# Routing of the last token tile: overflow homes settled one tile early, slot products of that tile moved to the Vector engine, and a paced start for the late expert-weight split

A Trainium2 kernel in raw Bass, reviewed for correctness before it was run.

## The reference

~~~python
import numpy as np
import jax
import jax.numpy as jnp
def _softmax(x, axis=-1):
    return jax.nn.softmax(x, axis=axis)
def _gelu(x):
    return jax.nn.gelu(x, approximate=True)
def _silu(x):
    return jax.nn.silu(x)
def _sigmoid(x):
    return jax.nn.sigmoid(x)
def _layernorm(x, axis=-1, eps=1e-05):
    m = jnp.mean(x, axis=axis, keepdims=True)
    v = jnp.var(x, axis=axis, keepdims=True)
    return (x - m) / jnp.sqrt(v + eps)
def _scatter_add(tgt, idx, src, axis=0):
    return tgt.at[idx].add(src)
def _segment_sum(src, seg, n):
    return jax.ops.segment_sum(src, seg, n)
kernel_name = 'mk_seq_preln_d1_jaxref_r4_e4cb5b'
def setup_inputs(seed: int=0):
    np.random.seed(seed)
    _w = jnp.asarray
    def _L0_attn_setup():
        import jax, jax.numpy as jnp
        import numpy as np
        LN_EPS = 1e-05
        WKV_EPS = 1e-08
        def _layernorm(x, g, b):
            mu = jnp.mean(x, axis=-1, keepdims=True)
            var = jnp.mean((x - mu) ** 2, axis=-1, keepdims=True)
            return (x - mu) * jax.lax.rsqrt(var + LN_EPS) * g + b
        def _time_mix(xn, Wr, Ww, Wk, Wv, Wo, time_decay):
            r = jax.nn.sigmoid(jnp.einsum('bsd,ed->bse', xn, Wr))
            w = -jnp.exp(jnp.einsum('bsd,ed->bse', xn, Ww))
            k = jnp.einsum('bsd,ed->bse', xn, Wk)
            v = jnp.einsum('bsd,ed->bse', xn, Wv)
            ewk = jnp.exp(w + k)
            decay = jnp.exp(time_decay)
            def step(carry, inp):
                num, den = carry
                e, vt = inp
                num = decay * num + e * vt
                den = decay * den + e
                wkv = num / (den + WKV_EPS)
                return ((num, den), wkv)
            B, S, D = xn.shape
            init = (jnp.zeros((B, D), xn.dtype), jnp.zeros((B, D), xn.dtype))
            (num_f, den_f), wkv = jax.lax.scan(step, init, (jnp.swapaxes(ewk, 0, 1), jnp.swapaxes(v, 0, 1)))
            wkv = jnp.swapaxes(wkv, 0, 1)
            out = jnp.einsum('bsd,ed->bse', r * wkv, Wo)
            final_state = jnp.stack([num_f, den_f], axis=1)
            return (out, final_state)
        def _channel_mix(xn, Wkey, Wval, Wrec):
            k = jnp.einsum('bsd,fd->bsf', xn, Wkey)
            k = jnp.square(jax.nn.relu(k))
            v = jnp.einsum('bsf,df->bsd', k, Wval)
            r = jax.nn.sigmoid(jnp.einsum('bsd,ed->bse', xn, Wrec))
            return r * v
        def _reference_tuple_inner(x, ln1_g, ln1_b, ln2_g, ln2_b, Wr, Ww, Wk, Wv, Wo, time_decay, time_first, Wkey, Wval, Wrec):
            tm, new_state = _time_mix(_layernorm(x, ln1_g, ln1_b), Wr, Ww, Wk, Wv, Wo, time_decay)
            x = x + tm
            x = x + _channel_mix(_layernorm(x, ln2_g, ln2_b), Wkey, Wval, Wrec)
            return (x, new_state)
        key = jax.random.key(seed)
        ks = jax.random.split(key, 16)
        B, S, D, F = (4, 512, 256, 1024)
        xavier_d = float(np.sqrt(6.0 / (D + D)))
        xavier_df = float(np.sqrt(6.0 / (D + F)))
        u = lambda k, sh, s: jax.random.uniform(k, sh, jnp.float32, -s, s)
        return {'x': jax.random.normal(ks[0], (B, S, D), jnp.float32), 'ln1_g': jnp.ones((D,), jnp.float32), 'ln1_b': jnp.zeros((D,), jnp.float32), 'ln2_g': jnp.ones((D,), jnp.float32), 'ln2_b': jnp.zeros((D,), jnp.float32), 'Wr': u(ks[1], (D, D), xavier_d), 'Ww': u(ks[2], (D, D), xavier_d), 'Wk': u(ks[3], (D, D), xavier_d), 'Wv': u(ks[4], (D, D), xavier_d), 'Wo': u(ks[5], (D, D), xavier_d), 'time_decay': jax.random.uniform(ks[6], (D,), jnp.float32, -1.0, 0.0), 'time_first': jax.random.uniform(ks[7], (D,), jnp.float32, -1.0, 1.0), 'Wkey': u(ks[8], (F, D), xavier_df), 'Wval': u(ks[9], (D, F), xavier_df), 'Wrec': u(ks[10], (D, D), xavier_d)}
    _L0_attn_in = _L0_attn_setup()
    def _L0_ffn_setup():
        import jax, jax.numpy as jnp
        import numpy as np
        DMODEL = 256
        N_EXPERTS = 32
        EXPERT_SIZE = 128
        N_HEADS = 4
        WEIGHT_SCALE = 1.0
        key = jax.random.key(seed)
        k0, k1, k2, k3 = jax.random.split(key, 4)
        x = jax.random.normal(k0, (2, 512, DMODEL), dtype=jnp.float32)
        expert_sel = jax.random.normal(k1, (N_EXPERTS, DMODEL), dtype=jnp.float32) * DMODEL ** (-0.5)
        keys = jax.random.normal(k2, (N_EXPERTS, DMODEL, EXPERT_SIZE), dtype=jnp.float32) * DMODEL ** (-0.5)
        values = jax.random.normal(k3, (N_EXPERTS, EXPERT_SIZE, DMODEL), dtype=jnp.float32) * (N_EXPERTS * EXPERT_SIZE) ** (-0.5)
        return {'x': x, 'expert_sel': expert_sel, 'keys': keys, 'values': values}
    _L0_ffn_in = _L0_ffn_setup()
    _d = {'L0_attn_x': _L0_attn_in['x'], 'L0_attn_ln1_g': _L0_attn_in['ln1_g'], 'L0_attn_ln1_b': _L0_attn_in['ln1_b'], 'L0_attn_ln2_g': _L0_attn_in['ln2_g'], 'L0_attn_ln2_b': _L0_attn_in['ln2_b'], 'L0_attn_Wr': _L0_attn_in['Wr'], 'L0_attn_Ww': _L0_attn_in['Ww'], 'L0_attn_Wk': _L0_attn_in['Wk'], 'L0_attn_Wv': _L0_attn_in['Wv'], 'L0_attn_Wo': _L0_attn_in['Wo'], 'L0_attn_time_decay': _L0_attn_in['time_decay'], 'L0_attn_time_first': _L0_attn_in['time_first'], 'L0_attn_Wkey': _L0_attn_in['Wkey'], 'L0_attn_Wval': _L0_attn_in['Wval'], 'L0_attn_Wrec': _L0_attn_in['Wrec'], 'L0_ffn_expert_sel': _L0_ffn_in['expert_sel'], 'L0_ffn_keys': _L0_ffn_in['keys'], 'L0_ffn_values': _L0_ffn_in['values']}
    _x0 = _d['L0_attn_x']
    _d['L0_attn_x'] = jax.random.normal(jax.random.fold_in(jax.random.key(seed), 1), (8, 1024, 256), dtype=_x0.dtype)
    del _x0
    return _d
def reference(L0_attn_x, L0_attn_ln1_g, L0_attn_ln1_b, L0_attn_ln2_g, L0_attn_ln2_b, L0_attn_Wr, L0_attn_Ww, L0_attn_Wk, L0_attn_Wv, L0_attn_Wo, L0_attn_time_decay, L0_attn_time_first, L0_attn_Wkey, L0_attn_Wval, L0_attn_Wrec, L0_ffn_expert_sel, L0_ffn_keys, L0_ffn_values):
    def _L0_attn_ref(x, ln1_g, ln1_b, ln2_g, ln2_b, Wr, Ww, Wk, Wv, Wo, time_decay, time_first, Wkey, Wval, Wrec):
        import jax, jax.numpy as jnp
        import numpy as np
        LN_EPS = 1e-05
        WKV_EPS = 1e-08
        def _layernorm(x, g, b):
            mu = jnp.mean(x, axis=-1, keepdims=True)
            var = jnp.mean((x - mu) ** 2, axis=-1, keepdims=True)
            return (x - mu) * jax.lax.rsqrt(var + LN_EPS) * g + b
        def _time_mix(xn, Wr, Ww, Wk, Wv, Wo, time_decay):
            r = jax.nn.sigmoid(jnp.einsum('bsd,ed->bse', xn, Wr))
            w = -jnp.exp(jnp.einsum('bsd,ed->bse', xn, Ww))
            k = jnp.einsum('bsd,ed->bse', xn, Wk)
            v = jnp.einsum('bsd,ed->bse', xn, Wv)
            ewk = jnp.exp(w + k)
            decay = jnp.exp(time_decay)
            def step(carry, inp):
                num, den = carry
                e, vt = inp
                num = decay * num + e * vt
                den = decay * den + e
                wkv = num / (den + WKV_EPS)
                return ((num, den), wkv)
            B, S, D = xn.shape
            init = (jnp.zeros((B, D), xn.dtype), jnp.zeros((B, D), xn.dtype))
            (num_f, den_f), wkv = jax.lax.scan(step, init, (jnp.swapaxes(ewk, 0, 1), jnp.swapaxes(v, 0, 1)))
            wkv = jnp.swapaxes(wkv, 0, 1)
            out = jnp.einsum('bsd,ed->bse', r * wkv, Wo)
            final_state = jnp.stack([num_f, den_f], axis=1)
            return (out, final_state)
        def _channel_mix(xn, Wkey, Wval, Wrec):
            k = jnp.einsum('bsd,fd->bsf', xn, Wkey)
            k = jnp.square(jax.nn.relu(k))
            v = jnp.einsum('bsf,df->bsd', k, Wval)
            r = jax.nn.sigmoid(jnp.einsum('bsd,ed->bse', xn, Wrec))
            return r * v
        def _reference_tuple_inner(x, ln1_g, ln1_b, ln2_g, ln2_b, Wr, Ww, Wk, Wv, Wo, time_decay, time_first, Wkey, Wval, Wrec):
            tm, new_state = _time_mix(_layernorm(x, ln1_g, ln1_b), Wr, Ww, Wk, Wv, Wo, time_decay)
            x = x + tm
            x = x + _channel_mix(_layernorm(x, ln2_g, ln2_b), Wkey, Wval, Wrec)
            return (x, new_state)
        return _reference_tuple_inner(x, ln1_g, ln1_b, ln2_g, ln2_b, Wr, Ww, Wk, Wv, Wo, time_decay, time_first, Wkey, Wval, Wrec)[0]
    def _L0_ffn_ref(x, expert_sel, keys, values):
        import jax, jax.numpy as jnp
        import numpy as np
        DMODEL = 256
        N_EXPERTS = 32
        EXPERT_SIZE = 128
        N_HEADS = 4
        WEIGHT_SCALE = 1.0
        B, S, D = x.shape
        xt = x.reshape(-1, D)
        N = xt.shape[0]
        sel_logits = jnp.einsum('nd,ed->ne', xt, expert_sel)
        gates = jax.nn.sigmoid(sel_logits)
        sel_val, sel_idx = jax.lax.top_k(gates, N_HEADS)
        gate_full = jnp.zeros_like(gates).at[jnp.arange(N)[:, None], sel_idx].set(sel_val)
        scores = jax.nn.relu(jnp.einsum('nd,edf->nef', xt, keys))
        scores = scores * gate_full[:, :, None]
        out = jnp.einsum('nef,efv->nv', scores, values)
        return out.reshape(B, S, -1)
    x = L0_attn_x
    x = x + _L0_attn_ref(_layernorm(x, axis=-1), L0_attn_ln1_g, L0_attn_ln1_b, L0_attn_ln2_g, L0_attn_ln2_b, L0_attn_Wr, L0_attn_Ww, L0_attn_Wk, L0_attn_Wv, L0_attn_Wo, L0_attn_time_decay, L0_attn_time_first, L0_attn_Wkey, L0_attn_Wval, L0_attn_Wrec)
    x = x + _L0_ffn_ref(_layernorm(x, axis=-1), L0_ffn_expert_sel, L0_ffn_keys, L0_ffn_values)
    return x
_drawn_inputs = setup_inputs
def setup_inputs(seed=0):
    import zlib
    import numpy as np
    out = dict(_drawn_inputs(seed))
    spreads = {'L0_attn_ln1_g': (1.0, 0.2),
     'L0_attn_ln1_b': (0.0, 0.1),
     'L0_attn_ln2_g': (1.0, 0.2),
     'L0_attn_ln2_b': (0.0, 0.288)}
    factors = {}
    for name, (base, spread) in spreads.items():
        noise = np.random.default_rng([zlib.crc32(name.encode()), seed]).standard_normal(out[name].shape)
        drawn = base * np.exp(spread * noise) if base else spread * noise
        out[name] = jnp.asarray(drawn.astype(out[name].dtype))
    for name, factor in factors.items():
        out[name] = (out[name] * factor).astype(out[name].dtype)
    return out
~~~

## The kernel before

This version passed the check below.

Parts that the change does not touch are left out, as marked.

~~~python
from contextlib import ExitStack
import numpy as np
import concourse.bass as bass
from concourse import mybir
F32 = mybir.dt.float32
F32R = mybir.dt.float32r
BF16 = mybir.dt.bfloat16
U32 = mybir.dt.uint32
I32 = mybir.dt.int32
ALU = mybir.AluOpType
ACT = mybir.ActivationFunctionType
AX_X = mybir.AxisListType.X
P = 128
LN_EPS = 1e-5
WKV_EPS = 1e-8
B, S, D, F = 8, 1024, 256, 1024
E, DE, TOPK = 32, 128, 4
N = B * S
TILE = 512
NT = N // TILE
J = TILE // P
KD = D // P
KF = F // P
assert S == 2 * TILE and D == 256
ROW = D + TOPK
BLOCK = 256
SUB = BLOCK // P
MAIN = N - TILE
LIST = MAIN + BLOCK
OVERFLOW = E * LIST
EMPTY = OVERFLOW + TOPK * TILE
LIST_ROWS = EMPTY + BLOCK
assert (TOPK + 1) * (MAIN + 1) > N * TOPK
RING = 8
UNIT = P
UNITS = -(-((N * TOPK - E) // UNIT + E) // (SUB * RING)) * SUB * RING
NSTEPS = UNITS // SUB
NBLOCKS = UNITS
OUT_ROWS = N * TOPK
W = KD * DE + D
LOADS = 8
ROUND_FIRST, SPLIT_FIRST = 3, 4
FILLS = 4
RESID_PIECES = 4
RESID_PIECE = N // P // RESID_PIECES
PART = E // LOADS
SPACED = 2 * OUT_ROWS
C_IDENT, C_TRI, C_EXPERT, C_LIST, C_OUTROW, C_BLOCK = 0, 128, 256, 288, 320, 336
C_END = C_BLOCK + UNITS
def after(eng, sem, count):
    if isinstance(count, int) and count <= 0:
        return
    eng.wait_ge(sem, count)
def program(nc, x, w_time, w_out, w_rec, w_key, w_val, ln_params, decay_in, sel_in, expert_in,
            consts_in, out, lists, expert_rows, residual):
    with ExitStack() as whole:
        def sem(name):
            return whole.enter_context(nc.semaphore(name))
        def keep(name, shape, dt=F32):
            return whole.enter_context(nc.sbuf_tensor(name, shape, dt))
        consts = keep("consts", [P, C_END])
        gates = keep("gates", [P, N // P, TOPK])
        list_end = keep("list_end", [P, E])
        count = keep("count", [P, E])
        full = keep("full", [P, E])
        zeros = keep("zeros", [P, ROW])
        ones_bf = keep("ones_bf", [P, P], BF16)
        tri_bf = keep("tri_bf", [P, P], BF16)
        ident = consts[:, C_IDENT:C_IDENT + P]
        HALF = E * W * 4
        arena_at = -(-nc.sbuf_base // 32) * 32
        keep("arena", [P, 2, E * W])
        assert nc.sbuf_base == arena_at + 2 * HALF
        experts_w = nc.alloc_sbuf_tensor_at("experts_w", [P, 2, E, W], F32R, offset=arena_at)
        experts_raw = nc.alloc_sbuf_tensor_at("experts_raw", [P, E, W], F32, offset=arena_at + HALF)
# ... lines 76 to 82 left out
        resid = nc.alloc_sbuf_tensor_at("resid", [P, N // P, D], F32, offset=arena_at)
        assert N // P * D * 4 <= HALF
        resid_loaded = [sem(f"resid_loaded_{h}") for h in ("first", "rest")]
        with ExitStack() as experts:
            expert_phase(nc, experts, sem, locals())
        with ExitStack() as combine:
            combine_phase(nc, combine, sem, locals())
def mix_phase(nc, mix, sem, g):
    x, out = g["x"], g["out"]
    consts, gates, list_end, zeros = g["consts"], g["gates"], g["list_end"], g["zeros"]
    count, full = g["count"], g["full"]
    ones_bf, tri_bf, ident = g["ones_bf"], g["tri_bf"], g["ident"]
    residual, lists = g["residual"], g["lists"]
# ... lines 96 to 98 left out
    def sb(name, shape, dt=F32):
        return mix.enter_context(nc.sbuf_tensor(name, shape, dt))
# ... lines 101 to 113 left out
    LO_ROW, BIAS_ROWS = 32, P
# ... lines 115 to 131 left out
    ln = sb("ln", [P, 4, KD])
    loaded = {n: sem(f"loaded_{n}") for n in "consts t k v o r ln decay sel".split()}
    bias_done = sem("bias_done")
    folded = sem("folded")
# ... lines 136 to 139 left out
    KRING = 4
    x_sb = sb("x_sb", [P, 2, J, D])
    xn1 = shared(1, "xn1", [2, J, D], F32)
    ratio = sb("ratio", [P, 2, J])
    xn1t_hi, xn1t_lo = (shared(1, f"xn1t_{h}", [KD, TILE]) for h in ("hi", "lo"))
    th_r = shared(1, "th_r", [KD, TILE], F32)
    u = shared(1, "u", [KD, TILE], F32)
    den = shared(1, "den", [KD, TILE], F32)
    num = shared(1, "num", [KD, TILE], F32)
    carry = sb("carry", [P, 2, KD])
    y_hi, y_lo = (shared(1, f"y_{h}", [KD, TILE]) for h in ("hi", "lo"))
    xp = sb("xp", [P, 2, J, D])
    xn2 = shared(1, "xn2", [J, D], F32)
    xn2t_hi, xn2t_lo = (sb(f"xn2t_{h}", [P, KD, TILE], F32R) for h in ("hi", "lo"))
    kr = sb("kr", [P, KRING, TILE])
    ksq = sb("ksq", [P, KRING, TILE])
    k_hi, k_lo = (shared(0, f"k_{h}", [KF, TILE]) for h in ("hi", "lo"))
    th_c = sb("th_c", [P, J, D])
    rows = sb("rows", [P, 2, J, ROW])
    x3t = sb("x3t", [P, KD, TILE])
    stats = sb("stats", [P, 3, J, 6])
    mv = sb("mv", [P, 3, J, 2])
    rs = sb("rs", [P, 3, J])
    shift_n = sb("shift_n", [P, 3, J])
    minus_mean = sb("minus_mean", [P, 3, J])
    ln_a = sb("ln_a", [P, 3, J])
    ln_b = sb("ln_b", [P, J])
    ln_c = sb("ln_c", [P, J])
    ln_d = sb("ln_d", [P, J])
    eg = sb("eg", [P, J, E])
    gate = sb("gate", [P, J, E])
    top8 = sb("top8", [P, J, 8])
    top8_at = sb("top8_at", [P, J, 8], U32)
    chosen = sb("chosen", [P, J * TOPK, E])
    mask = sb("mask", [P, J, E], BF16)
    place = sb("place", [P, J, E])
    slot_f = sb("slot_f", [P, J * TOPK])
    slot = sb("slot", [P, 2, J * TOPK], U32)
    out_row = sb("out_row", [P, J, TOPK])
    expert = sb("expert", [P, J, TOPK])
    full_before = sb("full_before", [P, E])
    shift = sb("shift", [P, E])
    over = ksq[:, 3, 0:J * E].rearrange("p (j e) -> p j e", j=J)
    blocks_i = sb("blocks_i", [P, E], I32)
    blocks = sb("blocks", [P, E])
    upto = sb("upto", [P, E])
    diag = ksq[0:E, 2, 0:3 * E].rearrange("e (c f) -> e c f", c=3)
    column = sb("column", [E, 3])
    passed = sb("passed", [E, UNITS], BF16)
    spread = ksq[0:E, 1, 0:P].bitcast(BF16).rearrange("e (c f) -> e c f", c=2)
    pe_, pb, pf, pt = (kr[:, n, 0:UNITS] for n in range(KRING))
    pr = ksq[:, 0, 0:UNITS]
    ps = mix.enter_context(nc.psum_tensor("ps", [P, 8, 512], F32))
    TR, PR, VAL, MISC = 0, 2, 4, 6
    PLAN = PR
    def per(n):
        return [sem(s) for s in n.split()]
    x_loaded = per("x_loaded_even x_loaded_odd")
    x1_stored = per("x1_stored_even x1_stored_odd")
    scattered = per("scattered_even scattered_odd")
    t1_ready, proj_ready, o_ready, t2_ready, key_ready, t3_ready, logits_ready, rec_ready, val_ready, \
        rank_ready = per("t1_ready proj_ready o_ready t2_ready key_ready t3_ready logits_ready rec_ready "
                         "val_ready rank_ready")
    u_ready, thr_ready, e_ready, hi1_ready, yhi_ready, hi2_ready, kr_ready, ksq_ready, khi_ready, \
# ... lines 204 to 207 left out
    xn1_ready, xn1t_ready, ku_ready, ev_ready, den_ready, num_ready, carry_ready, rden_ready, \
        thn_ready, \
        y_ready, xp_ready, xn2_ready, xn2t_ready, klo_ready, cm_ready, x1_ready, x3_ready = per(
            "xn1_ready xn1t_ready ku_ready ev_ready den_ready num_ready carry_ready rden_ready "
            "thn_ready "
            "y_ready xp_ready xn2_ready xn2t_ready klo_ready cm_ready x1_ready x3_ready")
    route_step, mask_ready, rank_used, place_ready, slot_ready = per(
        "route_step mask_ready rank_used place_ready slot_ready")
    rs_ready = per("rs1_ready rs2_ready rs3_ready")
    ln_step = per("ln1_step ln2_step ln3_step")
    over_done, area_cleared, eg_exp = per("over_done area_cleared eg_exp")
    plan_step, plan_counts, filled, experts_rounded, experts_split = per(
        "plan_step plan_counts filled experts_rounded experts_split")
    experts_loaded = [sem(f"experts_loaded_{n}") for n in range(LOADS)]
    den2_ready, yprod_ready, xx_ready, placed_ready, scattered_q = per(
        "den2_ready yprod_ready xx_ready placed_ready scattered_q")
    def settled_on(eng, s, count):
        if isinstance(count, int):
            eng.wait_ge(s, count)
        else:
            with eng.register() as value:
                eng.reg_mov(value, count)
                eng.wait_ge(setup_v, 1)
                eng.wait_ge(s, value)
    def landed(eng, sems, p, pair, back, each=1):
        after(eng, sems[(p - back) % 2], 16 * each * (pair + (p - back) // 2 + 1))
    STEPS = NT + 3
    OUTPUTS_AT, RANKS_AT, ROUTE_AT = 4, 2, 5
    def stages(t):
        if not isinstance(t, int):
            return True, True, True, True, True
        return t < NT, 1 <= t <= NT, 2 <= t <= NT + 1, t + 1 < NT, 3 <= t <= NT + 2
# ... lines 240 to 247 left out
    def part(n):
        return slice(n * PART, (n + 1) * PART)
    def fill(eng, first, end):
        eng.wait_ge(plan_counts, 1)
        for e in range(first, end, FILLS):
            _, at = nc.values_load_multi_w_load_instructions(
                fill_row[0:1, e:e + FILLS], engines=(eng.engine,), min_val=0, max_val=OVERFLOW - UNIT)
            for row in at:
                eng.dma_start(lists[bass.ds(row, UNIT), :], zeros[:]).then_inc(filled, 16)
        eng.wait_ge(filled, 16 * E)
    with nc.Block() as block:
        @block.sync
        def _(sp):
            sp.dma_start(x_sb[:, 0], x[0:TILE, :].rearrange("(j p) d -> p j d", p=P)).then_inc(x_loaded[0], 16)
            for name, to, source in (("decay", decay[:], "decay_in"), ("ln", ln[:], "ln_params"),
                                     ("t", raw_t[:], "w_time"), ("consts", consts[:], "consts_in"),
# ... lines 264 to 268 left out
            for row in range(OVERFLOW, LIST_ROWS, UNIT):
                sp.dma_start(lists[row:row + UNIT, :], zeros[:]).then_inc(area_cleared, 16)
            def step(t, p, pair):
                has_t, has_u, has_v, has_next, _ = stages(t)
# ... lines 273 to 280 left out
                if isinstance(t, int) and t == NT:
                    sp.wait_ge(o_ready, NT)
                    sp.wait_ge(xp_ready, NT)
                    sp.wait_ge(t2_ready, 2 * NT)
                    for n in range(LOADS):
                        sp.dma_start(experts_raw[:, part(n), :], g["expert_in"][:, part(n), :]
# ... lines 287 to 289 left out
            for stored in x1_stored:
                sp.wait_ge(stored, 16 * NT // 2)
        @block.tensor
        def _(pe):
# ... lines 294 to 313 left out
            def step(t, p, pair):
                has_t, has_u, has_v, has_next, _ = stages(t)
                U, V = t - 1, t - 2
# ... lines 317 to 323 left out
                if isinstance(t, int) and t == 0:
# ... lines 325 to 330 left out
                    mm.then_inc(bias_done, 1)
                    pe.wait_ge(loaded["consts"], 16)
                    t1(t, 0)
                    pe.wait_ge(split_lo, 1)
# ... lines 335 to 394 left out
                if has_v:
                    pe.wait_ge(x3t_ready, 2 * V + 2)
                    if not has_u:
                        pe.wait_ge(rank_used, V)
                    elif isinstance(t, int) and V == 0:
                        pe.wait_ge(loaded["sel"], 16)
# ... lines 401 to 426 left out
                def ranks():
# ... lines 428 to 432 left out
                    else:
                        pe.wait_ge(rank_used, V)
                    for j in range(J + 1):
                        cols = ps[:, TR, j * E:(j + 1) * E]
# ... lines 437 to 490 left out
        def _(act):
# ... lines 492 to 501 left out
            def step(t, p, pair):
                has_t, has_u, has_v, has_next, _ = stages(t)
                U, V = t - 1, t - 2
# ... lines 505 to 621 left out
                if last:
                    round_experts(SPLIT_FIRST, LOADS)
            def round_experts(first, end):
                act.wait_ge(val_ready, NT)
                for n in range(first, end):
                    act.wait_ge(experts_loaded[n], 16)
# ... lines 628 to 632 left out
        def _(dve):
# ... lines 634 to 645 left out
            def lo1(tile):
                for k in range(KD):
                    dve.wait_ge(hi1_ready, 2 * tile + k + 1)
                    dve.tensor_tensor(xn1t_lo[:, k, :], ps[:, TR + k, :], xn1t_hi[:, k, :].bitcast(F32),
                                      ALU.subtract).then_inc(xn1t_ready, 1)
            def split(hi, lo, raw, n):
                dve.wait_ge(split_hi, n + 1)
                dve.tensor_tensor(lo[:], raw[:], hi[:].bitcast(F32),
                                  ALU.subtract).then_inc(split_lo, 1)
            def split_experts(first, end):
                for n in range(first, end):
                    dve.wait_ge(experts_rounded, n + 1)
                    dve.tensor_tensor(experts_w[:, 1, part(n), :], experts_raw[:, part(n), :],
                                      experts_w[:, 0, part(n), :].bitcast(F32),
                                      ALU.subtract).then_inc(experts_split, 1)
            def first_norm_stats(tile, q):
                ln_stats(0, x_sb[:, q], tile)
                ln_aggr(0, tile)
            def step(t, p, pair):
                has_t, has_u, has_v, has_next, _ = stages(t)
                U, V = t - 1, t - 2
                opening, closing = (isinstance(t, int) and t == n for n in (NT - 1, NT))
                if isinstance(t, int) and t == 0:
                    dve.memset(minus_half[:], -0.5)
                    dve.memset(two_eps[:], 2.0 * WKV_EPS)
                    dve.memset(ones_f[:], 1.0)
                    dve.memset(zeros[:], 0.0).then_inc(setup_v, 1)
                    dve.wait_ge(x_loaded[0], 16)
                    first_norm_stats(t, 0)
# ... lines 675 to 685 left out
                    dve.wait_ge(setup_v, 3)
                    dve.tensor_scalar(bias_t[:, 2:4], bias_t[:, 2:4], 0.5, None, ALU.mult).then_inc(setup_v, 1)
                    dve.wait_ge(loaded["consts"], 16)
                    dve.tensor_copy(tri_bf[:], consts[:, C_TRI:C_TRI + P])
                    dve.tensor_copy(list_end[:], consts[:, C_LIST:C_LIST + E])
# ... lines 691 to 727 left out
                if has_t:
                    for m in range(KD):
                        dve.wait_ge(u_ready, 2 * t + m + 1)
                        dve.wait_ge(proj_ready, 8 * t + m + 5)
                        dve.tensor_tensor(u[:, m, :], ps[:, PR + m, :], u[:, m, :],
                                          ALU.subtract).then_inc(ku_ready, 1)
                if has_u:
                    for k in range(KD):
                        dve.wait_ge(hi2_ready, 2 * U + k + 1)
                        dve.tensor_tensor(xn2t_lo[:, k, :], ps[:, TR + k, :], xn2t_hi[:, k, :].bitcast(F32),
                                          ALU.subtract).then_inc(xn2t_ready, 1)
                if has_t:
                    for m in range(KD):
# ... lines 741 to 744 left out
                if isinstance(t, int) and V == NT - 1:
                    dve.wait_ge(rs_ready[2], NT)
                    split_experts(0, SPLIT_FIRST)
                def k_rest(m):
                    if has_u:
                        dve.wait_ge(ksq_ready, KF * U + m + 1)
                        dve.wait_ge(khi_ready, KF * U + m + 1)
                        dve.tensor_tensor(k_lo[:, m, :], ksq[:, m % KRING, :], k_hi[:, m, :].bitcast(F32),
                                          ALU.subtract).then_inc(klo_ready, 1)
                def scan(which, buf, m, before, ready):
                    if not has_t:
# ... lines 756 to 762 left out
                def save_carry(which, buf, ready):
                    if has_t and p == 0:
                        dve.wait_ge(ready, 2 * t + 2)
                        dve.tensor_copy(carry[:, which, :], buf[:, :, TILE - 1]).then_inc(carry_ready, 1)
                scan(0, den, 0, ev_ready, den_ready)
                scan(0, den, 1, ev_ready, den_ready)
# ... lines 769 to 792 left out
                def y_low():
                    if has_t:
                        for m in range(KD):
                            dve.wait_ge(yhi_ready, 2 * t + m + 1)
                            dve.tensor_tensor(y_lo[:, m, :], th_r[:, m, :], y_hi[:, m, :].bitcast(F32),
                                              ALU.subtract).then_inc(y_ready, 1)
                for m in range(3 if opening else 4, KF):
                    if opening and m == 6:
# ... lines 801 to 814 left out
                if isinstance(t, int) and t == 0:
# ... lines 816 to 821 left out
                    for raw in (raw_k, raw_r):
                        for k in range(KD):
                            ins = dve.tensor_scalar(raw[:, k, :], raw[:, k, :], ln[:, 2, k:k + 1], None, ALU.mult)
                        ins.then_inc(folded, 1)
                    dve.wait_ge(loaded["v"], 16)
                    dve.tensor_scalar(raw_v[:], raw_v[:], 0.5, None, ALU.mult).then_inc(folded, 1)
                if has_v and not opening:
                    route_slots(t, p, pair, V)
            RS = 6
            def route(t, p, pair, V):
# ... lines 832 to 846 left out
                after_route(4)
                landed(dve, scattered, p, pair, 4, J * TOPK)
                dve.scalar_tensor_tensor(rows[:, p, :, D:ROW], expert[:], float(SPACED), out_row[:],
                                         ALU.mult, ALU.add).then_inc(route_step, 1)
                after_route(5)
                dve.tensor_scalar(out_row[:], out_row[:], float(TILE * TOPK), None, ALU.add)
                after(dve, placed_ready, V)
                dve.tensor_tensor(
                    chosen[:].rearrange("p (j k) e -> p j k e", j=J),
                    consts[:, C_EXPERT:C_EXPERT + E].unsqueeze(1).unsqueeze(1).broadcast_to([P, J, TOPK, E]),
                    expert[:].unsqueeze(3).broadcast_to([P, J, TOPK, E]),
                    ALU.is_equal).then_inc(route_step, 1)
                after_route(6)
                with nc.allow_low_precision(reason="counts of 0 and 1 are exact"):
                    dve.tensor_reduce(mask[:], chosen[:].rearrange("p (j k) e -> p j e k", j=J), AX_X,
                                      ALU.add).then_inc(mask_ready, 1)
            def route_slots(t, p, pair, V):
                dve.wait_ge(rank_ready, V + 1)
                dve.tensor_tensor(place[:], ps[:, TR, 0:J * E].rearrange("p (j e) -> p j e", j=J),
                                  list_end[:].unsqueeze(1).broadcast_to([P, J, E]),
                                  ALU.add).then_inc(place_ready, 1)
                dve.wait_ge(place_ready, V + 1)
                dve.tensor_tensor(list_end[:], ps[:, TR, J * E:(J + 1) * E], list_end[:],
                                  ALU.add).then_inc(rank_used, 1)
                if isinstance(t, int) and V == NT - 1:
                    overflow()
                dve.wait_ge(placed_ready, V + 1)
                dve.tensor_reduce(slot_f[:], chosen[:], AX_X, ALU.add).then_inc(place_summed, 1)
                dve.wait_ge(place_summed, V + 1)
                landed(dve, scattered, p, pair, 4, J * TOPK)
                dve.tensor_copy(slot[:, p, :], slot_f[:]).then_inc(slot_ready, 1)
            def overflow():
                n = [0]
                def chained(ins):
                    n[0] += 1
                    ins.then_inc(over_step, 1)
                    dve.wait_ge(over_step, n[0])
                first = consts[:, C_LIST:C_LIST + E]
                dve.wait_ge(rank_used, NT)
                chained(dve.tensor_tensor(count[:], list_end[:], first, ALU.subtract))
                chained(dve.tensor_scalar(upto[:], count[:], float(MAIN), None, ALU.min))
                dve.tensor_tensor(fill_row[:], upto[:], first, ALU.add).then_inc(plan_counts, 1)
                chained(dve.tensor_scalar(full[:], count[:], float(MAIN), None, ALU.is_gt))
                chained(dve.tensor_tensor_scan(full_before[:], zeros[:, 0:E], full[:], 0.0, ALU.add, ALU.add))
                chained(dve.tensor_tensor(full_before[:], full_before[:], full[:], ALU.subtract))
                chained(dve.tensor_scalar(shift[:], full_before[:], float(TILE), float(OVERFLOW - MAIN),
                                          ALU.mult, ALU.add))
                chained(dve.tensor_tensor(shift[:], shift[:], first, ALU.subtract))
                dve.wait_ge(place_ready, NT)
                chained(dve.tensor_tensor(over[:], place[:], first.unsqueeze(1).broadcast_to([P, J, E]),
                                          ALU.subtract))
                chained(dve.tensor_scalar(over[:], over[:], float(MAIN), None, ALU.is_ge))
                chained(dve.tensor_tensor(over[:], over[:], shift[:].unsqueeze(1).broadcast_to([P, J, E]),
                                          ALU.mult))
                dve.tensor_tensor(place[:], place[:], over[:], ALU.add).then_inc(over_done, 1)
            def make_plan():
                n = [0]
                def chained(ins):
                    n[0] += 1
                    ins.then_inc(plan_step, 1)
                    dve.wait_ge(plan_step, n[0])
                dve.wait_ge(plan_counts, 1)
                chained(dve.tensor_scalar(blocks_i[:], count[:], float(UNIT - 1), None, ALU.add))
                chained(dve.tensor_scalar(blocks_i[:], blocks_i[:], UNIT.bit_length() - 1, None,
                                          ALU.logical_shift_right))
                chained(dve.tensor_copy(blocks[:], blocks_i[:]))
                chained(dve.tensor_tensor_scan(upto[:], zeros[:, 0:E], blocks[:], 0.0, ALU.add, ALU.add))
                for c, row in enumerate((upto, blocks, full)):
                    chained(dve.tensor_tensor(diag[:, c, :], row[0:E, :], ident[0:E, 0:E], ALU.mult))
                chained(dve.tensor_reduce(column[:], diag[:], AX_X, ALU.add))
                dve.tensor_scalar(passed[:], consts[0:E, C_BLOCK:C_END], column[:, 0:1], None, ALU.is_ge)
                dve.tensor_scalar(spread[:, 0, :], ones_bf[0:E, :], column[:, 1:2], None, ALU.mult)
                dve.tensor_scalar(spread[:, 1, :], ones_bf[0:E, :], column[:, 2:3], None,
                                  ALU.mult).then_inc(plan_counts, 1)
                dve.wait_ge(plan_counts, 3)
                dve.tensor_copy(pe_[:], ps[:, PLAN, 0:UNITS])
                dve.tensor_tensor(pb[:], consts[:, C_BLOCK:C_END], ps[:, PLAN + 1, 0:UNITS], ALU.subtract)
                chained(dve.tensor_copy(pf[:], ps[:, PLAN + 2, 0:UNITS]))
                chained(dve.tensor_scalar(plan_mark[:], pe_[:], 1.0, float(SPACED), ALU.add, ALU.mult))
                chained(dve.tensor_scalar(plan_expert[:], pe_[:], float(E - 1), None, ALU.min))
                chained(dve.tensor_scalar(pt[:], pe_[:], float(LIST), None, ALU.mult))
                chained(dve.scalar_tensor_tensor(pr[:], pb[:], float(UNIT), pt[:], ALU.mult, ALU.add))
                chained(dve.scalar_tensor_tensor(pt[:], pf[:], float(TILE), pt[:], ALU.mult, ALU.subtract))
                chained(dve.tensor_scalar(pt[:], pt[:], float(OVERFLOW - MAIN), None, ALU.add))
                chained(dve.scalar_tensor_tensor(pt[:], pb[:], float(MAIN // UNIT), pt[:], ALU.is_ge, ALU.mult))
                chained(dve.tensor_tensor(pr[:], pr[:], pt[:], ALU.add))
                chained(dve.tensor_scalar(pt[:], pr[:], -1.0, float(EMPTY), ALU.mult, ALU.add))
                chained(dve.scalar_tensor_tensor(pt[:], pe_[:], float(E), pt[:], ALU.is_ge, ALU.mult))
                dve.tensor_tensor(plan_row[:], pr[:], pt[:], ALU.add).then_inc(plan_ready, 1)
            over_step = sem("over_step")
            place_summed = sem("place_summed")
            run(dve, step)
            make_plan()
            split_experts(SPLIT_FIRST, LOADS)
        @block.gpsimd
        def _(pool):
            def ln_scale(n, tile):
                settled_on(pool, mv_ready[n], tile + 1)
                pool.tensor_scalar(ln_a[:, n, :], mv[:, n, :, 1], LN_EPS, 1.0, ALU.add,
                                   ALU.mult).then_inc(ln_step[n], 1)
                pool.tensor_scalar(minus_mean[:, n, :], mv[:, n, :, 0], 0.0, -1.0, ALU.add, ALU.mult)
                pool.wait_ge(ln_step[n], LN * tile + 1)
                pool.tensor_tensor(rs[:, n, :], ln_a[:, n, :], minus_half[:], ALU.pow).then_inc(ln_step[n], 1)
                pool.wait_ge(ln_step[n], LN * tile + 2)
                pool.tensor_tensor(shift_n[:, n, :], minus_mean[:, n, :], rs[:, n, :],
                                   ALU.mult).then_inc(rs_ready[n], 1)
            LN = 2
            L0 = 7
            def ln0_scale(tile, q):
                s = ln_step[0]
                settled_on(pool, mv_ready[0], tile + 1)
                pool.tensor_scalar(ln_a[:, 0, :], mv[:, 0, :, 1], LN_EPS, 1.0, ALU.add, ALU.mult).then_inc(s, 1)
                pool.tensor_scalar(minus_mean[:, 0, :], mv[:, 0, :, 0], 0.0, -1.0, ALU.add, ALU.mult)
                pool.wait_ge(s, L0 * tile + 1)
                pool.tensor_tensor(ln_b[:], ln_a[:, 0, :], minus_half[:], ALU.pow).then_inc(s, 1)
# ... lines 962 to 976 left out
            def split(n, hi, lo, raw):
                pool.wait_ge(split_hi, n + 3)
                pool.tensor_tensor(lo[:], raw[:], hi[:].bitcast(F32), ALU.subtract).then_inc(split_rest, 1)
            def scatter(t, q, first, last):
                if not stages(t)[4]:
                    return
                if first == 0:
                    if isinstance(t, int) and t == NT + 2:
                        pool.wait_ge(area_cleared, 16 * (LIST_ROWS - OVERFLOW) // UNIT)
                    settled_on(pool, slot_ready, t - 2)
                for n in range(first, last):
                    pool.indirect_dma_start(
                        lists, bass.IndirectOffsetOnAxis(ap=slot[:, q, n:n + 1], axis=0),
                        rows[:, q, n // TOPK, :], None).then_inc(scattered[q], 16)
            def step(t, p, pair):
                has_t, has_u, has_v, has_next, _ = stages(t)
                U, V = t - 1, t - 2
                if isinstance(t, int) and t == 0:
                    ln0_scale(t, 0)
                opening, closing, ending = (isinstance(t, int) and t == n for n in (NT - 1, NT, NT + 1))
                def places(tile):
                    pool.wait_ge(place_ready, tile + 1)
                    if isinstance(tile, int) and tile == NT - 1:
                        pool.wait_ge(over_done, 1)
                    pool.tensor_tensor(chosen[:].rearrange("p (j k) e -> p j k e", j=J),
                                       chosen[:].rearrange("p (j k) e -> p j k e", j=J),
                                       place[:].unsqueeze(2).broadcast_to([P, J, TOPK, E]),
                                       ALU.mult).then_inc(placed_ready, 1)
                if has_u:
                    ln_scale(1, U)
                    if isinstance(t, int) and U == 0:
                        split(1, wr_hi, wr_lo, raw_r)
                        split(2, wv_hi, wv_lo, raw_v)
                if closing:
                    places(V - 1)
                ahead = 6 if ending else 2
                scatter(t, 1 - p, 0, ahead)
                if has_u:
                    pool.wait_ge(xn2_ready, U + 1)
                    pool.tensor_tensor(xp[:, 1 - p], xp[:, 1 - p], x_sb[:, 1 - p], ALU.add).then_inc(xx_ready, 1)
                if has_v:
                    if not isinstance(V, int) or V > 0:
                        settled_on(pool, x3_ready, V)
                    ln_scale(2, V)
                scatter(t, 1 - p, ahead, 6)
                if has_next:
                    ln0_scale(t + 1, 1 - p)
                scatter(t, 1 - p, 6, 10)
                if has_t:
                    for m in range(KD):
                        pool.wait_ge(thn_ready, 2 * t + m + 1)
                        pool.wait_ge(rden_ready, 2 * t + m + 1)
                        pool.tensor_tensor(th_r[:, m, :], th_r[:, m, :], u[:, m, :],
                                           ALU.mult).then_inc(yprod_ready, 1)
                scatter(t, 1 - p, 10, 16)
                if isinstance(t, int) and t == 0:
                    split(0, wk_hi, wk_lo, raw_k)
                if has_v and not opening:
                    places(V)
            run(pool, step)
            for done in scattered:
                pool.wait_ge(done, 16 * NT // 2 * J * TOPK)
def expert_phase(nc, scope, sem, g):
    ident, plan_ready = g["ident"], g["plan_ready"]
    plan_expert, plan_row, plan_mark = g["plan_expert"], g["plan_row"], g["plan_mark"]
    lists, expert_rows = g["lists"], g["expert_rows"]
    resid, residual, resid_loaded = g["resid"], g["residual"], g["resid_loaded"]
    def sb(name, shape, dt=F32):
        return scope.enter_context(nc.sbuf_tensor(name, shape, dt))
    def sems(name, n):
        return [sem(f"{name}_{i}") for i in range(n)]
    w = g["experts_w"]
    SLOTS = RING // 2
    H_LAG, Y_LAG = 2, 4
    HBANKS, YBANKS = 2, 2
    keys = sb("keys", [P, SLOTS, SUB, 2, KD * DE], F32R)
    xr = sb("xr", [P, SLOTS, SUB, ROW])
    xt_hi, xt_lo = (sb(f"xt_{h}", [P, SLOTS, KD, BLOCK], F32R) for h in ("hi", "lo"))
    h_hi, h_lo = (sb(f"h_{h}", [P, SLOTS, BLOCK], F32R) for h in ("hi", "lo"))
# ... lines 1056 to 1058 left out
    ps = scope.enter_context(nc.psum_tensor("ps2", [P, 8, 512], F32))
    XT, H, Y = 0, SLOTS, SLOTS + HBANKS
# ... lines 1061 to 1073 left out
    def expert_of(eng, unit):
        return eng.value_load(plan_expert[0:1, bass.ds(unit, 1)], min_val=0, max_val=E - 1)
    def of_units(eng, table, step, top):
        _, values = nc.values_load_multi_w_load_instructions(
            table[0:1, bass.ds(step * SUB, SUB)], engines=(eng.engine,), min_val=0, max_val=top)
        return values
    def enters(i):
        return not isinstance(i, int) or i < NSTEPS
    def lagging(i, lag):
        return not isinstance(i, int) or lag <= i < NSTEPS + lag
    def settled_on(eng, s, n, also=None):
        if isinstance(n, int):
            eng.wait_ge(s, n)
# ... lines 1087 to 1095 left out
    with nc.Block() as block:
# ... lines 1097 to 1178 left out
        def _(dve):
# ... lines 1180 to 1182 left out
            def step(i, r, ring):
                if enters(i):
# ... lines 1185 to 1192 left out
                    dve.tensor_tensor(mark[:], xr[:, q, :, D:ROW],
                                      plan_mark[:, bass.ds(i * SUB, SUB)].unsqueeze(2).broadcast_to([P, SUB, TOPK]),
                                      ALU.subtract).then_inc(mark_ready, 1)
                    dve.wait_ge(xhi_ready, i + 1)
                    dve.tensor_tensor(xt_lo[:, q].rearrange("p k b -> p (k b)"), ps[:, XT + q, :],
                                      xt_hi[:, q].rearrange("p k b -> p (k b)").bitcast(F32),
                                      ALU.subtract).then_inc(x_ready, 1)
                    if r < RING - 1:
                        load_expert(i + 1, r + 1)
# ... lines 1202 to 1214 left out
        def _(pool):
            def step(i, r, ring):
                settled_on(pool, ycopy_ready, i + 1, dest_ready)
                for s in range(SUB):
                    pool.indirect_dma_start(
                        expert_rows, bass.IndirectOffsetOnAxis(ap=dest[:, r, s:s + 1], axis=0), y[:, r, s, :],
                        None, bounds_check=OUT_ROWS - 1, oob_is_err=False).then_inc(sent[r], 16)
            loop(pool, step)
            for r in range(RING):
                pool.wait_ge(sent[r], 16 * SUB * NSTEPS // RING)
def combine_phase(nc, scope, sem, g):
    gates, expert_rows, resid, out = g["gates"], g["expert_rows"], g["resid"], g["out"]
    resid_loaded = g["resid_loaded"]
    GROUPS = 2
    STEPS = N // P // GROUPS
    DEPTH = 8
    ye = scope.enter_context(nc.sbuf_tensor("ye", [P, DEPTH, GROUPS, TOPK, D], F32))
# ... lines 1232 to 1234 left out
    ADDS = TOPK * GROUPS
    assert DEPTH * GROUPS == RESID_PIECE
    with nc.Block() as block:
# ... lines 1238 to 1252 left out
        def _(dve):
            def step(i, r, ring):
                if r == 0:
                    first = isinstance(ring, int) and ring == 0
                    dve.wait_ge(resid_loaded[not first], 16 if first else 16 * (RESID_PIECES - 1))
                dve.wait_ge(ye_loaded[r], 16 * (ring + 1))
                for k in range(TOPK):
# ... lines 1260 to 1276 left out
def kernel(**inputs):
# ... lines 1278 to 1307 left out
    for name, v in laid.items():
        arrays[f"in_{name}"] = np.ascontiguousarray(v)
        args[name] = nc.dram_tensor(f"in_{name}", v.shape, mybir.dt.from_np(v.dtype), kind="ExternalInput").ap()
    args["out"] = nc.dram_tensor("out_dram", (N, D), F32, kind="ExternalOutput").ap()
    args["lists"] = nc.dram_tensor("lists", (LIST_ROWS, ROW), F32, kind="Internal").ap()
    args["expert_rows"] = nc.dram_tensor("expert_rows", (N * TOPK, D), F32, kind="Internal").ap()
    args["residual"] = nc.dram_tensor("residual", (N, D), F32, kind="Internal").ap()
# ... lines 1315 to 1318 left out
~~~

## The change

The change shortens the chain from the last tile's ranks to its scatter. The experts that might outgrow their main list are found after tile NT-2, using the lower threshold `MAIN - TILE`. Only the comparison with `full_from`, the shift and the slot product are then left for the last tile, and the Vector engine does them itself without a round trip to GpSimd. The list ends and fill rows are computed after the slots are released, and the remaining `split_experts` work is held until half of the last tile's scatters have landed, so that it does not compete with them.

~~~diff
--- before.py
+++ after.py
@@ -29,9 +29,9 @@
 LIST = MAIN + BLOCK
 OVERFLOW = E * LIST
 EMPTY = OVERFLOW + TOPK * TILE
 LIST_ROWS = EMPTY + BLOCK
-assert (TOPK + 1) * (MAIN + 1) > N * TOPK
+assert (TOPK + 1) * (MAIN - TILE + 1) > MAIN * TOPK
 RING = 8
 UNIT = P
 UNITS = -(-((N * TOPK - E) // UNIT + E) // (SUB * RING)) * SUB * RING
 NSTEPS = UNITS // SUB
@@ -39,8 +39,9 @@
 OUT_ROWS = N * TOPK
 W = KD * DE + D
 LOADS = 8
 ROUND_FIRST, SPLIT_FIRST = 3, 4
+HELD = 8
 FILLS = 4
 RESID_PIECES = 4
 RESID_PIECE = N // P // RESID_PIECES
 PART = E // LOADS
@@ -178,8 +179,9 @@
     out_row = sb("out_row", [P, J, TOPK])
     expert = sb("expert", [P, J, TOPK])
     full_before = sb("full_before", [P, E])
     shift = sb("shift", [P, E])
+    full_from = sb("full_from", [P, E])
     over = ksq[:, 3, 0:J * E].rearrange("p (j e) -> p j e", j=J)
     blocks_i = sb("blocks_i", [P, E], I32)
     blocks = sb("blocks", [P, E])
     upto = sb("upto", [P, E])
@@ -874,32 +876,49 @@
                 dve.tensor_reduce(slot_f[:], chosen[:], AX_X, ALU.add).then_inc(place_summed, 1)
                 dve.wait_ge(place_summed, V + 1)
                 landed(dve, scattered, p, pair, 4, J * TOPK)
                 dve.tensor_copy(slot[:, p, :], slot_f[:]).then_inc(slot_ready, 1)
-            def overflow():
+                if isinstance(t, int) and V == NT - 2:
+                    overflow_homes()
+                if isinstance(t, int) and V == NT - 1:
+                    list_ends()
+            def over_chain():
                 n = [0]
                 def chained(ins):
                     n[0] += 1
                     ins.then_inc(over_step, 1)
                     dve.wait_ge(over_step, n[0])
+                return chained
+            chained_over = over_chain()
+            def overflow_homes():
+                first = consts[:, C_LIST:C_LIST + E]
+                dve.wait_ge(rank_used, NT - 1)
+                dve.tensor_scalar(full_from[:], first, float(MAIN), None, ALU.add)
+                chained_over(dve.tensor_tensor(count[:], list_end[:], first, ALU.subtract))
+                chained_over(dve.tensor_scalar(full[:], count[:], float(MAIN - TILE), None, ALU.is_gt))
+                chained_over(dve.tensor_tensor_scan(full_before[:], zeros[:, 0:E], full[:], 0.0, ALU.add, ALU.add))
+                chained_over(dve.tensor_tensor(full_before[:], full_before[:], full[:], ALU.subtract))
+                chained_over(dve.tensor_scalar(shift[:], full_before[:], float(TILE), float(OVERFLOW - MAIN),
+                                               ALU.mult, ALU.add))
+                chained_over(dve.tensor_tensor(shift[:], shift[:], first, ALU.subtract))
+            def overflow():
+                dve.wait_ge(place_ready, NT)
+                chained_over(dve.tensor_tensor(over[:], place[:], full_from[:].unsqueeze(1).broadcast_to([P, J, E]),
+                                               ALU.is_ge))
+                chained_over(dve.tensor_tensor(over[:], over[:], shift[:].unsqueeze(1).broadcast_to([P, J, E]),
+                                               ALU.mult))
+                dve.tensor_tensor(place[:], place[:], over[:], ALU.add).then_inc(over_done, 1)
+                dve.wait_ge(over_done, 1)
+                dve.tensor_tensor(chosen[:].rearrange("p (j k) e -> p j k e", j=J),
+                                  chosen[:].rearrange("p (j k) e -> p j k e", j=J),
+                                  place[:].unsqueeze(2).broadcast_to([P, J, TOPK, E]),
+                                  ALU.mult).then_inc(placed_ready, 1)
+            def list_ends():
                 first = consts[:, C_LIST:C_LIST + E]
                 dve.wait_ge(rank_used, NT)
-                chained(dve.tensor_tensor(count[:], list_end[:], first, ALU.subtract))
-                chained(dve.tensor_scalar(upto[:], count[:], float(MAIN), None, ALU.min))
+                chained_over(dve.tensor_tensor(count[:], list_end[:], first, ALU.subtract))
+                chained_over(dve.tensor_scalar(upto[:], count[:], float(MAIN), None, ALU.min))
                 dve.tensor_tensor(fill_row[:], upto[:], first, ALU.add).then_inc(plan_counts, 1)
-                chained(dve.tensor_scalar(full[:], count[:], float(MAIN), None, ALU.is_gt))
-                chained(dve.tensor_tensor_scan(full_before[:], zeros[:, 0:E], full[:], 0.0, ALU.add, ALU.add))
-                chained(dve.tensor_tensor(full_before[:], full_before[:], full[:], ALU.subtract))
-                chained(dve.tensor_scalar(shift[:], full_before[:], float(TILE), float(OVERFLOW - MAIN),
-                                          ALU.mult, ALU.add))
-                chained(dve.tensor_tensor(shift[:], shift[:], first, ALU.subtract))
-                dve.wait_ge(place_ready, NT)
-                chained(dve.tensor_tensor(over[:], place[:], first.unsqueeze(1).broadcast_to([P, J, E]),
-                                          ALU.subtract))
-                chained(dve.tensor_scalar(over[:], over[:], float(MAIN), None, ALU.is_ge))
-                chained(dve.tensor_tensor(over[:], over[:], shift[:].unsqueeze(1).broadcast_to([P, J, E]),
-                                          ALU.mult))
-                dve.tensor_tensor(place[:], place[:], over[:], ALU.add).then_inc(over_done, 1)
             def make_plan():
                 n = [0]
                 def chained(ins):
                     n[0] += 1
@@ -936,8 +955,9 @@
             over_step = sem("over_step")
             place_summed = sem("place_summed")
             run(dve, step)
             make_plan()
+            dve.wait_ge(scattered[1], 16 * (NT // 2 * J * TOPK - HELD))
             split_experts(SPLIT_FIRST, LOADS)
         @block.gpsimd
         def _(pool):
             def ln_scale(n, tile):
@@ -995,10 +1015,8 @@
                     ln0_scale(t, 0)
                 opening, closing, ending = (isinstance(t, int) and t == n for n in (NT - 1, NT, NT + 1))
                 def places(tile):
                     pool.wait_ge(place_ready, tile + 1)
-                    if isinstance(tile, int) and tile == NT - 1:
-                        pool.wait_ge(over_done, 1)
                     pool.tensor_tensor(chosen[:].rearrange("p (j k) e -> p j k e", j=J),
                                        chosen[:].rearrange("p (j k) e -> p j k e", j=J),
                                        place[:].unsqueeze(2).broadcast_to([P, J, TOPK, E]),
                                        ALU.mult).then_inc(placed_ready, 1)
@@ -1030,9 +1048,9 @@
                                            ALU.mult).then_inc(yprod_ready, 1)
                 scatter(t, 1 - p, 10, 16)
                 if isinstance(t, int) and t == 0:
                     split(0, wk_hi, wk_lo, raw_k)
-                if has_v and not opening:
+                if has_v and not opening and not (isinstance(V, int) and V == NT - 1):
                     places(V)
             run(pool, step)
             for done in scattered:
                 pool.wait_ge(done, 16 * NT // 2 * J * TOPK)
~~~

## The check

The check is the build for the chip, then a run in the instruction-level simulator with its race detector on. The run must end, and the outputs must be finite and agree with the reference within bounds. The ways it can end:

A. it passes
B. a data race: two accesses to the same memory (SBUF, PSUM or DRAM) that nothing orders, a PSUM bank conflict among them
C. a semaphore race: a wait that different increments can meet, or an increment or clear that is not ordered with a wait and can change what the wait sees
D. deadlock or hang: instructions wait on each other for ever, whether the build finds the cycle, the simulator stops, or the run times out
E. NaN or inf turns up in an output or on the way
F. wrong values: finite, but they differ from the reference by more than the check allows
G. a read of memory that was never written or still holds another tile's data, or an access out of bounds
H. the build refuses the kernel: no space, an operand or instruction that the hardware rules do not allow, or a check of the builder such as low-precision accumulation
I. the chip stops the program with an error

## The review, before the run

**Overflow arithmetic.** MAIN = 7680, TILE = 512 and LIST = 7936. `full` now means more than 7168 entries after 15 tiles. An expert outside that set has at most 7168 entries, so a chosen token's place in its list is at most 7168 + 511 = 7679, below MAIN. The tile-15 entries of a full expert fit in 512 overflow rows. Five full experts would need 5 · 7169 = 35845 entries, but only 30720 exist, so four homes suffice and EMPTY is not reached. `make_plan` reads the same `full`, which nothing rewrites, so `pf` agrees with `full_before`. A full expert that never overflows has no block with `pb >= MAIN // UNIT`. All values stay below 2^24. Safe.

**`over_step`.** One counter now spans three functions: six increments in `overflow_homes`, two in `overflow` and two in `list_ends`. Each is followed by its own wait, 1 to 10. `chained_over` is created before `over_step` is bound, but the closure looks it up only during `run`. `full_from` carries no increment, but it precedes a chained instruction on the same in-order engine, as the existing memsets do. Safe.

**`list_end`, `count`.** `dve.wait_ge(rank_used, NT - 1)` at V = NT-2 and `rank_used, NT` at V = NT-1 match one increment per tile. Safe.

**`chosen`, `place`, `placed_ready`.** GpSimd adds 15 increments (tiles 0 to 14) and skips V = NT-1; DVE adds the sixteenth. DVE has already waited for 15 in `route_slots` of tile 14, so the two engines' increments are ordered. `after(dve, placed_ready, V)` guards the rewrite of `chosen`. `over_done` stands between the update of `place` and the product. The four-dimensional operand shape is one DVE already uses for `chosen`. Safe.

**`over` in `ksq[:, 3]`.** It is written at t = NT+1, after the last `k_rest` has waited for `khi_ready`. The timing is as before.

**`plan_counts`, fills.** The first increment now comes after `slot_ready`. The last tile's slots need PE and GpSimd, not the fills. Fill rows lie beyond the list ends, and the overflow area is still covered by `area_cleared`. No cycle found.

**SBUF.** `full_from` costs 128 bytes per partition. The aliases in `ksq` and `kr` suggest that space is tight, but the shown allocations do not show it exhausted.

**`scattered[1]`: least trust.** The new line is `dve.wait_ge(scattered[1], 16 * (NT // 2 * J * TOPK - HELD))`. The total is 8 · 16 = 128 DMAs, or 2048; the wait asks for 120 · 16 = 1920. DVE already knows of 1792 from `landed` for tile 13. All 16 scatters of tile 15 then go out on this one semaphore with no wait between them. The wait therefore needs 128 of 256 outstanding counts, and nothing says which.

The Trainium skill's page "DMA: Bandwidth & Descriptors" says that a DMA's sixteen counts arrive separately, and that two DMAs in flight on one semaphore can fill each other's count. Eight complete scatters or parts of all sixteen can meet this wait.

No data depends on it: the split touches expert weights ordered by `experts_rounded`. The wait cannot hang either, since GpSimd needs only `slot_ready` and `area_cleared`. As a synchronisation, though, it is ambiguous. The other DMA waits shown take whole totals or use separate semaphores: `experts_loaded_{n}`, the even and odd `scattered`, and `resid_loaded` split into "first" and "rest". A detector that judges the wait itself would refuse this one. One that treats a queue's DMAs as finishing in order would let it pass. HELD = 0 would remove the doubt.

Chances: A 38%, B 3%, C 50%, D 2%, E 0.5%, F 3%, G 1%, H 2%, I 0.5%.

Forecast: C.

## The result

The version failed with a semaphore race.

~~~text
SemaphoreRace: DVE (I-5898) waits for semaphore $121 scattered_odd >= 1920, which can be met by Pool (I-6719) (incremented it to 1808), Pool (I-6722) (incremented it to 1824), Pool (I-6725) (incremented it to 1840), Pool (I-6728) (incremented it to 1856), Pool (I-6731) (incremented it to 1872), Pool (I-6734) (incremented it to 1888), Pool (I-6737) (incremented it to 1904), Pool (I-6740) (incremented it to 1920) and also by Pool (I-6743) (incremented it to 1936), Pool (I-6746) (incremented it to 1952), Pool (I-6749) (incremented it to 1968), Pool (I-6752) (incremented it to 1984), Pool (I-6755) (incremented it to 2000), Pool (I-6758) (incremented it to 2016), Pool (I-6761) (incremented it to 2032), Pool (I-6764) (incremented it to 2048): on hardware the wait may pass after either.
~~~

## The repair

A later version passed the same check. Against the failing version:

~~~diff
--- before.py
+++ after.py
@@ -215,20 +215,20 @@
             "y_ready xp_ready xn2_ready xn2t_ready klo_ready cm_ready x1_ready x3_ready")
     route_step, mask_ready, rank_used, place_ready, slot_ready = per(
         "route_step mask_ready rank_used place_ready slot_ready")
     rs_ready = per("rs1_ready rs2_ready rs3_ready")
     ln_step = per("ln1_step ln2_step ln3_step")
     over_done, area_cleared, eg_exp = per("over_done area_cleared eg_exp")
     plan_step, plan_counts, filled, experts_rounded, experts_split = per(
         "plan_step plan_counts filled experts_rounded experts_split")
     experts_loaded = [sem(f"experts_loaded_{n}") for n in range(LOADS)]
-    den2_ready, yprod_ready, xx_ready, placed_ready, scattered_q = per(
-        "den2_ready yprod_ready xx_ready placed_ready scattered_q")
+    den2_ready, yprod_ready, xx_ready, placed_ready, held_scattered = per(
+        "den2_ready yprod_ready xx_ready placed_ready held_scattered")
     def settled_on(eng, s, count):
         if isinstance(count, int):
             eng.wait_ge(s, count)
         else:
             with eng.register() as value:
                 eng.reg_mov(value, count)
                 eng.wait_ge(setup_v, 1)
                 eng.wait_ge(s, value)
     def landed(eng, sems, p, pair, back, each=1):
@@ -1001,19 +1001,21 @@
                 if not stages(t)[4]:
                     return
                 if first == 0:
                     if isinstance(t, int) and t == NT + 2:
                         pool.wait_ge(area_cleared, 16 * (LIST_ROWS - OVERFLOW) // UNIT)
                     settled_on(pool, slot_ready, t - 2)
                 for n in range(first, last):
                     pool.indirect_dma_start(
                         lists, bass.IndirectOffsetOnAxis(ap=slot[:, q, n:n + 1], axis=0),
-                        rows[:, q, n // TOPK, :], None).then_inc(scattered[q], 16)
+                        rows[:, q, n // TOPK, :], None).then_inc(
+                            held_scattered if isinstance(t, int) and t == NT + 2 and n >= J * TOPK - HELD
+                            else scattered[q], 16)
             def step(t, p, pair):
                 has_t, has_u, has_v, has_next, _ = stages(t)
                 U, V = t - 1, t - 2
                 if isinstance(t, int) and t == 0:
                     ln0_scale(t, 0)
                 opening, closing, ending = (isinstance(t, int) and t == n for n in (NT - 1, NT, NT + 1))
                 def places(tile):
                     pool.wait_ge(place_ready, tile + 1)
                     pool.tensor_tensor(chosen[:].rearrange("p (j k) e -> p j k e", j=J),
@@ -1046,20 +1048,21 @@
                         pool.wait_ge(rden_ready, 2 * t + m + 1)
                         pool.tensor_tensor(th_r[:, m, :], th_r[:, m, :], u[:, m, :],
                                            ALU.mult).then_inc(yprod_ready, 1)
                 scatter(t, 1 - p, 10, 16)
                 if isinstance(t, int) and t == 0:
                     split(0, wk_hi, wk_lo, raw_k)
                 if has_v and not opening and not (isinstance(V, int) and V == NT - 1):
                     places(V)
             run(pool, step)
-            for done in scattered:
-                pool.wait_ge(done, 16 * NT // 2 * J * TOPK)
+            pool.wait_ge(scattered[0], 16 * NT // 2 * J * TOPK)
+            pool.wait_ge(scattered[1], 16 * (NT // 2 * J * TOPK - HELD))
+            pool.wait_ge(held_scattered, 16 * HELD)
 def expert_phase(nc, scope, sem, g):
     ident, plan_ready = g["ident"], g["plan_ready"]
     plan_expert, plan_row, plan_mark = g["plan_expert"], g["plan_row"], g["plan_mark"]
     lists, expert_rows = g["lists"], g["expert_rows"]
     resid, residual, resid_loaded = g["resid"], g["residual"], g["resid_loaded"]
     def sb(name, shape, dt=F32):
         return scope.enter_context(nc.sbuf_tensor(name, shape, dt))
     def sems(name, n):
         return [sem(f"{name}_{i}") for i in range(n)]
~~~

## Which parts matter

Each of these was run through the same check:

- only the part of the repair at lines 224 to 225 (from `den2_ready, yprod_ready, xx_ready, placed_ready, scattered_q = per(`) of the failing version: failed with a semaphore race, as before
- the repair without its part at lines 1010 to 1010 (from `rows[:, q, n // TOPK, :], None).then_inc(scattered[q], 16)`) of the failing version: failed with a semaphore race ("SemaphoreRace: Pool (I-6767) waits for semaphore $121 scattered_odd >= 1920, which can be met by Pool (I-6719) (incremented it to 1808), Pool (I-6722) (incremented it to 1824), Pool (I-6725) (incremented it to 1840), Pool (I-6728) (incremented it to 1856), Pool (I-6731) (incremented it to 1872), Pool (I-6734) (incremented it to 1888), Pool (I-6737) (incremented it to 1904), Pool (I-6740) (incremented it to 1920) and also by Pool (I-6743) (incremented it to 1936), Pool (I-6746) (incremented it to 1952), Pool (I-6749) (incremented it to 1968), Pool (I-6752")
- the repair without its part at lines 1055 to 1056 (from `for done in scattered:`) of the failing version: deadlocked ("DeadlockException: Deadlock detected! / simulate(): machine quiescent with 5 timeline(s) still parked — deadlock: /   core 0 I-6771: parked on SemWait { wait: SyncWait { sync_type: semaphore, id: 121, ant_name: Some("scattered_odd"), wait_mode: sem_ge_imm, wait_value: Some(2048), wait_reg: None }, receive_overhead_ns: 8 }")

## Why

The fault is the new wait before the late split, taken together with the increment inside `scatter`:

`dve.wait_ge(scattered[1], 16 * (NT // 2 * J * TOPK - HELD))`

`rows[:, q, n // TOPK, :], None).then_inc(scattered[q], 16)`

**The arithmetic.** NT is 16 and J * TOPK is 16, so the odd semaphore collects 8 · 16 = 128 scatters, or 2048 counts. With HELD = 8 the wait asks for 1920. Step t = NT + 2 = 18 scatters tile 15. The seven odd tiles before it contribute 7 · 256 = 1792.

**The order of events.** DVE asks for those 1792 through `landed` before it writes tile 15's slots, and GpSimd waits on `slot_ready` before it scatters them. GpSimd then issues sixteen scatters on `scattered[1]`, and no wait in `scatter` separates one from the next. The tool lists exactly these: eight instructions that bring the count to 1808 and on to 1920, then eight more that bring it to 1936 and on to 2048. Nothing holds the second eight back until DVE has passed the wait. Their increments can therefore help to meet 1920, so reaching that value does not say which of the sixteen scatters are complete.

The earlier `landed` wait for 1792 also stops short of 2048. It is unambiguous because tile 15's scatters cannot be issued until DVE has passed it and then raised `slot_ready`.

**The repair.** The last eight scatters of step NT + 2 now increment `held_scattered`. `scattered[1]` then receives 120 increments of 16, which is 1920 in all. DVE's wait line is unchanged, but it now asks for the whole total, so only the completion of all 120 scatters can meet it. This is a cure. The intended point, after the first eight scatters of tile 15, also stays the same.

The runs of parts agree:

- With only the new name at lines 224 to 225, the semaphore race remains, because no increment has moved.
- Without the redirection at line 1010, the race remains. The reported waiter is now Pool's own new wait for 1920, which meets the same ambiguity with all 128 increments still on `scattered_odd`.
- Without the change at lines 1055 to 1056, the run deadlocks. In Pool's code order the sixteen scatters come first, inside `run(pool, step)`. The old closing loop `for done in scattered:` comes after them and asks for 2048 of a semaphore that now ends at 1920. No instruction is left to raise it. The message shows a wait parked on `scattered_odd` with value 2048.

So the redirected increment removes the race. The new closing waits keep Pool's count right and still cover the held scatters through `pool.wait_ge(held_scattered, 16 * HELD)`. The name at lines 224 to 225 only supplies the semaphore, in place of `scattered_q`, which the lines shown use nowhere else.

The rest of the change has no part in the fault. `overflow_homes`, the new `overflow`, `list_ends`, `full_from`, the lower threshold and the move of the last slot product to DVE all stay in the version that passed.

Two smaller repairs are conceivable: setting HELD to 0, so that the wait takes the full 2048, or dropping the DVE wait. Both are not run. The first could start the split later and the second could start it earlier. The evidence does not settle what either would cost in time.

## On a chip

The ambiguity is real on a chip: the Trainium skill's page "DMA: Bandwidth & Descriptors" says a transfer's sixteen counts land separately, so transfers sharing a semaphore can fill one another's count. From the code shown, the harm would be only to timing. The split that follows works on expert weights ordered by `experts_rounded`, and Pool's closing waits still take the full 2048; no chip run is shown.

## The review in hindsight

The forecast was right and named the line. The step that decided it was "The wait therefore needs 128 of 256 outstanding counts, and nothing says which." It came from three numbers: 2048 in total, 1920 asked for, 1792 already known. It also kept the question of data apart from the question of the wait, noting that "No data depends on it" and still choosing C.

One flaw is real but small. The comparison "The other DMA waits shown take whole totals or use separate semaphores" does not state the test that matters. `landed` waits for a running total of 1792 on the same semaphore and is sound, because the later scatters on it need `slot_ready`, which DVE raises only after that wait. Asking whether a later increment can be in flight before the waiter passes separates the two waits exactly.

## What to carry to other kernels

When a wait asks for part of what a DMA semaphore will collect, list the DMAs that can be in flight on it at that moment. The wait shows that the wanted ones are complete only if no DMA beyond them can add to the semaphore before they have all landed. A wait used only for pacing is held to the same rule, even when no data hangs on it. To wait for some of a burst, give the rest its own semaphore and correct every later wait that counted the old total; leaving the closing wait at 2048 here ended in deadlock.
